# WKV token mixing followed by a top-2 mixture-of-experts layer

A Trainium2 kernel in raw Bass, and a series of changes to it. Each change is traced through the code, then its result is given.

The kernel normalises tokens in units of 512, forms exponentials and weighted context, transposes them on tensor, scans them with a decay on vector, and adds the quotient back to the input. Each unit is then routed: `rank_tokens` and `places` give every token two rows of `sorted_x`, gpsimd scatters normalised rows there, and pad rows fill each expert's last tile. `table_steps` builds a table of expert tiles per group, from which sync loads sorted tiles, tensor runs the gated expert matmuls, and sync stores the rows to `expert_y`. At the end gpsimd picks two rows per token and vector adds them, weighted, to the residual. Every engine has its own instruction list, and `wait` on marks (a semaphore and a count returned by `put`) orders the lists against each other.

## The inputs

The reference program's inputs, by name, type and shape:

~~~text
x: float32 [4, 1024, 1024]
ctx_2048: float32 [4, 1024, 1024]
L0_xattn_w: float32 [1024]
L0_xattn_u: float32 [1024]
L0_ffn_router_w: float32 [8, 1024]
L0_ffn_w1: float32 [8, 1024, 256]
L0_ffn_w2: float32 [8, 256, 1024]
L0_ffn_w3: float32 [8, 1024, 256]
~~~

## The kernel

This version passes the check below. Parts that the changes do not touch are left out, as marked.

~~~python
from contextlib import ExitStack
import concourse.bass as bass
from concourse import mybir
ALU = mybir.AluOpType
ACT = mybir.ActivationFunctionType
AX_X = mybir.AxisListType.X
F32 = mybir.dt.float32
BF16 = mybir.dt.bfloat16
I32 = mybir.dt.int32
U32 = mybir.dt.uint32
P = 128
EPS = 1e-5
U_CAP = 50.0
DMA = 16
class Signal:
    def __init__(self, handle):
        self.handle, self.count = handle, 0
class Streams:
    def __init__(self, engines):
        self.lists = {e: [] for e in engines}
        self.passed = {}
    def put(self, engine, instruction, signal=None, by=1):
        self.lists[engine].append((instruction, signal, by))
        if signal is None:
            return None
        signal.count += by
        return signal, signal.count
    def wait(self, engine, *marks):
        for mark in marks:
            if mark is None:
                continue
            signal, value = mark
            if self.passed.get((engine, signal), 0) < value:
                self.passed[engine, signal] = value
                self.lists[engine].append((None, signal, value))
    def emit(self, name, engine):
        for instruction, signal, number in self.lists[name]:
            if instruction is None:
                engine.wait_ge(signal.handle, number)
                continue
            made = instruction(engine)
            if signal is not None:
                made.then_inc(signal.handle, number)
def wkv_moe(nc, x, ctx, decay, bonus, router, w1, w2, w3, out):
    B, T, D = x.shape
    E, _, FF = w1.shape
    TOPK = 2
    TOKENS = B * T
    UNIT = 512
    UT = UNIT // P
    UNITS = TOKENS // UNIT
    PER_ROW = T // UNIT
    J = D // P
    GROUPS = 2
    GT = TOKENS // GROUPS
    GTILES = GT // P
    GUNITS = UNITS // GROUPS
    SPARE = E - 1
    KT = GT * TOPK // P + SPARE
    REGION = GT // P + 1
    GREG = E * REGION + SPARE
    FC = FF // P
# ... lines 63 to 66 left out
    sorted_x = nc.dram_tensor("sorted_x", [GROUPS * GREG * P, D], BF16, kind="Internal").ap()
    expert_y = [nc.dram_tensor(f"expert_y{g}", [KT * P, D], BF16, kind="Internal").ap() for g in range(GROUPS)]
    residual = nc.dram_tensor("residual", [TOKENS, D], F32, kind="Internal").ap()
    with ExitStack() as stack:
        def sb(name, shape, dt):
            return stack.enter_context(nc.sbuf_tensor(name, shape, dt))
        def sig(name):
            return Signal(stack.enter_context(nc.semaphore(name)))
        w13_sb = sb("w13_sb", [P, E * J * 2 * FF], BF16)
        w2_sb = sb("w2_sb", [P, E * FC * D], BF16)
        XUNITS, NSLOTS = 3, 6
        XSLOTS = XUNITS * UT
# ... lines 79 to 81 left out
        ND = 3
# ... lines 83 to 88 left out
        LATE = UT * D * 2 // (J * 2 * FF)
        x_third = w13_sb[:, (E - LATE) * J * 2 * FF:].bitcast(F32).rearrange("p (i d) -> p i d", i=UT)
        assert UNITS % XUNITS == XUNITS - 1
        def x_unit(u):
            k = u % XUNITS
            return x_third if k == XUNITS - 1 else x_sb[:, k * UT:(k + 1) * UT, :]
        def x_tile(t):
            return x_unit(t // UT)[:, t % UT, :]
        ident = sb("ident", [P, P], F32)
        ident_b = sb("ident_b", [P, P], BF16)
        before_b = sb("before_b", [P, P], BF16)
        ones_b = sb("ones_b", [P, P], BF16)
        eps_sb = sb("eps_sb", [P, 1], F32)
        router_t = sb("router_t", [P, J, R1], F32)
        router_sum = sb("router_sum", [P, E], F32)
        chan = sb("chan", [P, 2, J], F32)
# ... lines 105 to 125 left out
        iota_p = sb("iota_p", [P, E], F32)
        weight_sb = sb("weight_sb", [P, TOKENS // P, TOPK], F32)
        place_i = sb("place_i", [P, TOKENS // P, TOPK], I32)
        expert_sb = sb("expert_sb", [P, TOKENS // P, TOPK], F32)
        pad_f = sb("pad_f", [P, E], F32)
        pad_i = sb("pad_i", [P, GROUPS, E], I32)
        cnt_sb = sb("cnt_sb", [P, GROUPS, E], F32)
        table_i = sb("table_i", [P, GROUPS, 2, KT], I32)
        region_row = sb("region_row", [P, GROUPS, E], F32)
        TAB = (GTILES + 2) * E + 2 * E + 3 * KT + 2 * KT * E + 2 * E + GTILES + (E + 1) * GTILES * TOPK
        tab = sb("tab", [P, TAB], F32)
        XS, YB, PICKS = 8, 4, NSLOTS // TOPK
        ek_b = ek_odd[:, :].bitcast(BF16)
        xs_sb = ek_b[:, 0:XS * D].rearrange("p (s c t) -> p s c t", s=XS, c=J)
        y_sb = ek_b[:, XS * D:(XS + YB) * D].rearrange("p (s d) -> p s d", s=YB)
        num_b = num_sb[:, :, :].rearrange("p a b -> p (a b)").bitcast(BF16)
        silu_sb, h_sb, ht_sb = (num_b[:, i * 2 * FF:(i + 1) * 2 * FF].rearrange("p (s f) -> p s f", s=2)
                                for i in (2, 3, 4))
        pick_sb = xn_sb.rearrange("p (s k) d -> p s k d", k=TOPK)
        scan_f = scan_sb[:, :, :, :].rearrange("p a b c -> p (a b c)")
        res_slots = [ek_odd[:, (XS + YB) * D // 2 + i * D:(XS + YB) * D // 2 + (i + 1) * D] for i in range(2)]
        res_slots += [scan_f[:, 0:D], scan_f[:, D:2 * D], x1t_sb[:, :, :].rearrange("p a b -> p (a b)"),
                      den_sb[:, 0:2, :].rearrange("p a b -> p (a b)")]
        CB = len(res_slots)
        bank = [stack.enter_context(nc.psum_tensor(f"bank{i}", [P, 512], F32)) for i in range(8)]
# ... lines 151 to 173 left out
        s_pick = [sig(f"s_pick{i}") for i in range(PICKS)]
        s_out = [sig(f"s_out{i}") for i in range(8)]
        s_sum = sig("s_sum")
        S = Streams(("sync", "gpsimd", "scalar", "vector", "tensor"))
        put, wait = S.put, S.wait
        def diagonal(tile, compare, fill):
            made = put("gpsimd", lambda g: g.memset(tile[:, :], 1.0 - fill), s_const)
            wait("gpsimd", made)
            return put("gpsimd", lambda g: g.affine_select(
                out=tile[:, :], in_=tile[:, :], compare_op=compare, fill=fill, base=0,
                pattern=[[-1, P]], channel_multiplier=1), s_const)
        put("gpsimd", lambda g: g.memset(xn_sb[:, 0, :], 0.0), s_const)
        put("gpsimd", lambda g: g.memset(eps_sb[:, :], EPS), s_const)
        put("gpsimd", lambda g: g.memset(ones_b[:, :], 1.0), s_const)
        put("gpsimd", lambda g: g.memset(router_t[:, :, E:R1], 1.0), s_const)
        put("gpsimd", lambda g: g.memset(before_cnt[:, 0, :], 0.0), s_const)
        ones_f = x1t_sb[:, 0, 0:P]
        put("gpsimd", lambda g: g.memset(ones_f, 1.0), s_const)
        put("gpsimd", lambda g: g.iota(iota_e[:, :], pattern=[[1, E]], base=0, channel_multiplier=0,
                                       allow_small_or_imprecise_dtypes=True), s_const)
        put("gpsimd", lambda g: g.iota(iota_p[:, :], pattern=[[REGION * P, E]], base=0, channel_multiplier=1,
                                       allow_small_or_imprecise_dtypes=True), s_const)
        diagonal(ident, ALU.not_equal, 1.0)
        diagonal(ident_b, ALU.not_equal, 1.0)
# ... lines 198 to 208 left out
        small_in = put("scalar", lambda a: a.dma_start(router_rows, router[:, :]), s_setup_dma, DMA)
        wait("tensor", const, small_in)
        for j in range(J):
            put("tensor", lambda t, j=j: t.transpose(ps_small[:, j * E:(j + 1) * E],
                                                     router_rows[:, j * P:(j + 1) * P], ident[0:E, 0:E]))
        turned = put("tensor", lambda t: t.transpose(ps_b[:, 0:2 * J], rows, ident[0:2 * J, 0:2 * J]),
                     s_setup_pe)
        wait("vector", const, turned)
        router_in = put("vector", lambda v: v.tensor_copy(
            router_t[:, :, 0:E], ps_small[:, 0:J * E].rearrange("p (j e) -> p j e", j=J)), s_setup_dve)
        put("vector", lambda v: v.tensor_copy(
            chan[:, :, :], ps_b[:, 0:2 * J].rearrange("p (s j) -> p s j", s=2)), s_setup_dve)
        wait("vector", (s_setup_dve, s_setup_dve.count))
        put("vector", lambda v: v.tensor_scalar(chan_k[:, 2, :], chan[:, 1, :], 0.0, -1.0, ALU.max, ALU.mult),
            s_setup_dve)
# ... lines 224 to 230 left out
        decay_k, bonus_k, shift_k, scale_k = (chan_k[:, n, :] for n in range(4))
        wait("tensor", router_in)
        for j in range(J):
            summed = put("tensor", lambda t, j=j: t.matmul(ps_small[:, 0:E], ones_f, router_t[:, j, 0:E],
                                                           start=(j == 0), stop=(j == J - 1)),
                         s_setup_pe if j == J - 1 else None)
        wait("vector", summed)
        router_summed = put("vector", lambda v: v.tensor_copy(router_sum[:, :], ps_small[:, 0:E]), s_setup_dve)
        wait("vector", chan_ready)
        for g in range(GROUPS):
            regions = put("gpsimd", lambda q, g=g: q.iota(
                region_row[:, g, :], pattern=[[REGION * P, E]], base=g * GREG * P, channel_multiplier=0,
                allow_small_or_imprecise_dtypes=True), s_const)
        wait("vector", regions)
        wait("sync", const)
        zeroed = None
        for g in range(GROUPS):
            for t in range(SPARE):
                row = (g * GREG + E * REGION + t) * P
                zeroed = put("sync", lambda s, row=row: s.dma_start(sorted_x[row:row + P, :], xn_sb[:, 0, :]),
                             s_zero, DMA)
        w13 = w13_sb[:, :].rearrange("p (e c f) -> p e c f", e=E, c=J)
        w2v = w2_sb[:, :].rearrange("p (e c d) -> p e c d", e=E, c=FC)
        def load_w13(e, part):
            w = (w1, w3)[part]
            return put("gpsimd", lambda g: g.dma_start(
                w13[:, e, :, part * FF:(part + 1) * FF], w[e].rearrange("(c p) f -> p c f", p=P)), s_w13, DMA)
        def load_w2(e):
            return put("gpsimd", lambda g, e=e: g.dma_start(
                w2v[:, e, :, :], w2[e].rearrange("(c p) d -> p c d", p=P)), s_w2, DMA)
        x_in, v_in, stat, nrm, nmr, e_in, ev_in = {}, {}, {}, {}, {}, {}, {}
        te, tv, tx, den, num, inv, ym, x1t, x1m, routed_pe = {}, {}, {}, {}, {}, {}, {}, {}, {}, {}
        carried, scanned, added, spilled, squared, xn_m, scattered, copied_scores, route = (
            {}, {}, {}, {}, {}, {}, {}, {}, {})
        TENSOR_ADDS = (1, 2, 3, 6)
        N = UNITS * J
        def load_x(t):
            wait("sync", spilled.get(t // UT - XUNITS), xn_m.get(t - XSLOTS))
            x_in[t] = put("sync", lambda s: s.dma_start(x_tile(t), x_rows[t * P:(t + 1) * P, :]),
                          s_x[t % XSLOTS], DMA)
        def load_ctx(t):
            u, i = divmod(t, UT)
            wait("sync", tv.get((u - 2) * J + J - 1))
            v_in[t] = put("sync", lambda s: s.dma_start(ek_all[u % 2][:, 1, i, :], ctx_rows[t * P:(t + 1) * P, :]),
                          s_v[t % (2 * UT)], DMA)
        def first_norm(t):
            k = t % XSLOTS
            wait("vector", x_in[t], nmr.get(t - XSLOTS), nrm.get(t - XSLOTS))
            for h in range(2):
                mark = put("vector", lambda v, h=h: v.bn_stats(stats[:, t % 2, 6 * h:6 * h + 6],
                                                               x_tile(t)[:, h * 512:(h + 1) * 512]), s_stats)
            wait("vector", mark)
            stat[t] = put("vector", lambda v: v.bn_aggr(mv[:, k, :], stats[:, t % 2, :]), s_stats)
        def first_std(t):
            k = t % XSLOTS
            wait("scalar", stat[t], const, nmr.get(t - XSLOTS))
            mark = put("scalar", lambda a: a.activation(norm1[:, k, 0:1], mv[:, k, 1:2], ACT.Ln,
                                                        bias=eps_sb[:, 0:1]), s_norm1)
# ... lines 289 to 294 left out
        def half(h):
            return slice(h * D // 2, (h + 1) * D // 2)
        def exponential(t, h):
            u, i, k = t // UT, t % UT, t % XSLOTS
            wait("scalar", nmr[t], tv.get((u - 2) * J + J - 1))
            e_in[t, h] = put("scalar", lambda a: a.activation(
                ek_all[u % 2][:, 0, i, half(h)], x_tile(t)[:, half(h)], ACT.Exp,
                bias=norm1[:, k, 2:3], scale=norm1[:, k, 1:2]), s_exp)
        def weigh_ctx(t, h, engine="gpsimd", signal=s_ev):
            u, i = divmod(t, UT)
            wait(engine, e_in[t, h], v_in[t])
            buf = ek_all[u % 2]
            ev_in[t, h] = put(engine, lambda g: g.tensor_tensor(
                buf[:, 1, i, half(h)], buf[:, 0, i, half(h)], buf[:, 1, i, half(h)], ALU.mult), signal)
        def turn(n):
            u, j = divmod(n, J)
            buf = ek_all[u % 2]
            for part, (dst, marks, free, done, s) in enumerate((
                    (ps_e, e_in, den.get(n - 1), te, s_te), (ps_v[n % 2], ev_in, num.get(n - 2), tv, s_tv))):
                wait("tensor", const, free)
                if j % (J // 2) == 0:
                    wait("tensor", *(marks[u * UT + i, j // (J // 2)] for i in range(UT)))
                for i in range(UT):
                    done[n] = put("tensor", lambda t, i=i, dst=dst, part=part: t.transpose(
                        dst[:, i * P:(i + 1) * P], buf[:, part, i, j * P:(j + 1) * P], ident[:, :]),
                        s if i == UT - 1 else None)
        def turn_x(n):
            u, j = divmod(n, J)
            wait("tensor", x1t.get(n - 2))
            for i in range(UT):
                tx[n] = put("tensor", lambda t, i=i: t.matmul(
                    ps_x[n % 2][:, i * P:(i + 1) * P], x_unit(u)[:, i, j * P:(j + 1) * P], ident[:, :],
                    is_transpose=True, start=(i == 0), stop=(i == UT - 1 and not on_tensor(n)),
                    skip_group_check=True), s_tx if i == UT - 1 else None)
        def scan_exp(n):
            if (n // J) % PER_ROW:
                carried[n] = put("vector", lambda v: v.tensor_copy(
                    scan_sb[:, n % 2, :, 0:1], state[:, n % J, :].unsqueeze(2)), s_scan)
            scan(n, 0, ps_e, te[n])
        def scan(n, part, src, turned_m):
            j, first = n % J, (n // J) % PER_ROW == 0
            sums = scan_sb[:, n % 2, part, :]
            wait("vector", turned_m, carried.get(n))
            if first:
                put("vector", lambda v: v.tensor_copy(sums[:, 0:1], src[:, 0:1]), s_scan)
            scanned[n, part] = put("vector", lambda v: v.tensor_tensor_scan(
                out=sums[:, 1:UNIT + 1], data0=decay_k[:, j:j + 1].to_broadcast([P, UNIT]), data1=src[:, :],
                initial=0.0 if first else sums[:, 0:1], op0=ALU.mult, op1=ALU.add), s_scan)
        def add_bonus(n, part, src, dst, signal):
            j = n % J
            wait("vector", scanned[n, part])
            return put("vector", lambda v: v.scalar_tensor_tensor(
                out=dst[:, n % ND, :], in0=src[:, :], scalar=bonus_k[:, j:j + 1],
                in1=scan_sb[:, n % 2, part, 0:UNIT], op0=ALU.mult, op1=ALU.add), signal)
        def make_den(n):
            wait("vector", ym.get(n - ND))
            den[n] = add_bonus(n, 0, ps_e, den_sb, s_den)
            scan(n, 1, ps_v[n % 2], tv[n])
        def make_num(n):
            wait("vector", added.get(n - ND))
            num[n] = add_bonus(n, 1, ps_v[n % 2], num_sb, s_num)
            if (n // J) % PER_ROW < PER_ROW - 1:
                put("vector", lambda v: v.tensor_copy(
                    state[:, n % J, :].unsqueeze(2), scan_sb[:, n % 2, :, UNIT:UNIT + 1]), s_scan)
        def divide(n):
            j = n % J
            wait("scalar", den[n])
            mark = put("scalar", lambda a: a.activation(den_sb[:, n % ND, :], den_sb[:, n % ND, :], ACT.Ln,
                                                        scale=scale_k[:, j:j + 1]), s_log)
            wait("scalar", mark)
            inv[n] = put("scalar", lambda a: a.activation(den_sb[:, n % ND, :], den_sb[:, n % ND, :], ACT.Exp,
                                                          bias=shift_k[:, j:j + 1], scale=-1.0), s_inv)
        def quotient(n):
            wait("gpsimd", inv[n], num[n])
            ym[n] = put("gpsimd", lambda g: g.tensor_tensor(num_sb[:, n % ND, :], num_sb[:, n % ND, :],
                                                            den_sb[:, n % ND, :], ALU.mult), s_y)
        def on_tensor(n):
            return (n + 2) % J in TENSOR_ADDS
        def add_residual(n):
            wait("vector", tx[n], ym[n], routed_pe.get(n - 2), router_summed, summed)
            x1t[n] = added[n] = put("vector", lambda v: v.tensor_tensor(
                x1t_sb[:, n % 2, :], ps_x[n % 2][:, :], num_sb[:, n % ND, :], ALU.add), s_x1t)
        def accumulate(n):
            wait("tensor", ym[n])
            added[n] = put("tensor", lambda t: t.matmul(
                ps_x[n % 2][:, :], ident[:, :], num_sb[:, n % ND, :], start=False, stop=True,
                skip_group_check=True), s_sum_xy)
        def keep_sum(n):
            wait("scalar", added[n], routed_pe.get(n - 2), summed)
            x1t[n] = put("scalar", lambda a: a.activation(x1t_sb[:, n % 2, :], ps_x[n % 2][:, :], ACT.Copy),
                         s_x1t_act)
        def turn_back(n):
            u, j = divmod(n, J)
            wait("tensor", x1t[n], x1m.get(n - 1))
            if j == 0:
                wait("tensor", copied_scores.get(u - 1))
            for i in range(UT):
                put("tensor", lambda t, i=i: t.matmul(
# ... lines 393 to 398 left out
        def keep_x1(n):
            u, j = divmod(n, J)
            wait("scalar", routed_pe[n])
            x1m[n] = put("scalar", lambda a: a.activation(
                x_unit(u)[:, :, j * P:(j + 1) * P],
                ps_b[:, :].rearrange("p (i c) -> p i c", i=UT), ACT.Copy), s_x1)
        def spill(u):
            wait("sync", x1m[u * J + J - 1])
            spilled[u] = put("sync", lambda s: s.dma_start(
                residual[u * UNIT:(u + 1) * UNIT, :].rearrange("(i p) d -> p i d", p=P), x_unit(u)),
                s_spill[u % 2], DMA)
        def second_mean(u):
            wait("vector", routed_pe[u * J + J - 1], xn_m.get((u - 1) * UT + UT - 1))
            copied_scores[u] = put("vector", lambda v: v.tensor_copy(
                sc_sb[:, :, :], ps_score[:, 0:UT * R1].rearrange("p (i e) -> p i e", i=UT)), s_route)
            wait("vector", copied_scores[u])
            route["mean", u] = put("vector", lambda v: v.tensor_scalar(negmean[:, :], sc_sb[:, :, E], -1.0 / D,
                                                                       None, ALU.mult), s_route)
        def square(t):
            u, i = divmod(t, UT)
            wait("scalar", x1m[u * J + J - 1], route["mean", u], *scattered.get(t - NSLOTS, ()))
            if t < NSLOTS:
                wait("scalar", zeroed)
            squared[t] = put("scalar", lambda a: a.activation(
                xn_sb[:, t % NSLOTS, :], x_tile(t), ACT.Square, bias=negmean[:, i:i + 1],
                accum_out=sumsq[:, i:i + 1]), s_norm2)
        def second_std(u):
            wait("scalar", squared[u * UT + UT - 1], route.get(("soft", u - 1)))
            mark = put("scalar", lambda a: a.activation(norm2[:, 0, :], sumsq[:, :], ACT.Ln, scale=1.0 / D,
                                                        bias=eps_sb[:, 0:1]), s_norm2)
            wait("scalar", mark)
            route["std", u] = put("scalar", lambda a: a.activation(norm2[:, 1, :], norm2[:, 0, :], ACT.Exp,
                                                                   scale=-0.5), s_norm2)
            wait("vector", route["std", u])
            route["nmr", u] = put("vector", lambda v: v.tensor_tensor(norm2[:, 2, :], negmean[:, :], norm2[:, 1, :],
                                                                      ALU.mult), s_nmr2)
        def best_two(u):
            wait("vector", route["mean", u])
            for i in range(UT):
                mark = put("vector", lambda v, i=i: v.scalar_tensor_tensor(
# ... lines 439 to 470 left out
        def rank_tokens(u):
            wait("tensor", route["mask", u], route.get(("place", u - 1)), router_summed,
                 route.get(("counted", u // GUNITS - 1)))
            for i in range(UT):
# ... lines 475 to 481 left out
        def normed_row(t):
            u, i = divmod(t, UT)
            wait("scalar", route["nmr", u], squared[t])
            xn_m[t] = put("scalar", lambda a: a.activation(
                xn_sb[:, t % NSLOTS, :], x_tile(t), ACT.Identity, bias=norm2[:, 2, i:i + 1],
                scale=norm2[:, 1, i:i + 1]), s_xn)
        def score_gap(u):
            wait("vector", route["std", u])
            mark = put("vector", lambda v: v.tensor_tensor(gap[:, 0, :], top[:, :, 1], top[:, :, 0], ALU.subtract),
                       s_soft)
            wait("vector", mark)
            mark = put("vector", lambda v: v.tensor_tensor(gap[:, 0, :], gap[:, 0, :], norm2[:, 1, :], ALU.mult),
                       s_soft)
            wait("scalar", mark)
            route["exp", u] = put("scalar", lambda a: a.activation(gap[:, 1, :], gap[:, 0, :], ACT.Exp), s_norm2)
        def places(u):
            g, t0 = u // GUNITS, u * UT
            wait("vector", route["rank", u])
            mark = put("vector", lambda v: v.tensor_tensor(
                place[:, :, :], ps_small[:, 0:UT * E].rearrange("p (i e) -> p i e", i=UT),
                region_row[:, g, :].unsqueeze(1).to_broadcast([P, UT, E]), ALU.add), s_route)
            route["place", u] = mark
            wait("vector", mark)
            for k in range(TOPK):
                mark = put("vector", lambda v, k=k: v.tensor_tensor(
                    picked[:, k, :, :], chosen[:, k, :, :], place[:, :, :], ALU.mult), s_route)
            wait("vector", mark)
            mark = put("vector", lambda v: v.tensor_reduce(
                place_f[:, :, :], picked[:, :, :, :].rearrange("p k i e -> p (k i) e"), AX_X, ALU.add), s_route)
            wait("vector", mark)
            route["rows", u] = put("vector", lambda v: v.tensor_copy(
                place_i[:, t0:t0 + UT, :], place_f[:, :, :].rearrange("p k i -> p i k")), s_route)
        def weights(u):
            t0 = u * UT
            wait("vector", route["exp", u])
            mark = put("vector", lambda v: v.tensor_scalar(gap[:, 2, :], gap[:, 1, :], 1.0, None, ALU.add), s_soft)
            wait("vector", mark)
            mark = put("vector", lambda v: v.reciprocal(gap[:, 0, :], gap[:, 2, :]), s_soft)
            wait("vector", mark)
            put("vector", lambda v: v.tensor_copy(weight_sb[:, t0:t0 + UT, 0], gap[:, 0, :]), s_soft)
            route["soft", u] = put("vector", lambda v: v.tensor_tensor(
                weight_sb[:, t0:t0 + UT, 1], gap[:, 0, :], gap[:, 1, :], ALU.mult), s_soft)
        def scatter(t, k):
            wait("gpsimd", route["rows", t // UT], xn_m[t])
            scattered[t] = (put("gpsimd", lambda q: q.indirect_dma_start(
                out=sorted_x, out_offset=bass.IndirectOffsetOnAxis(ap=place_i[:, t, k:k + 1], axis=0),
                in_=xn_sb[:, t % NSLOTS, :], in_offset=None), s_scatter[t % NSLOTS], DMA),)
        def count_group(g):
            u = (g + 1) * GUNITS - 1
            wait("tensor", route["place", u], route["mask", u])
            route["total", g] = put("tensor", lambda t: t.matmul(
                ps_small[:, 0:E], ones_b[:, :], before_cnt[:, GTILES, :], start=True, stop=True), s_total)
            wait("vector", route["total", g])
            route["counted", g] = put("vector", lambda v: v.tensor_copy(cnt_sb[:, g, :], ps_small[:, 0:E]), s_table)
            wait("vector", route["counted", g])
            mark = put("vector", lambda v: v.scalar_tensor_tensor(
                out=pad_f[:, :], in0=cnt_sb[:, g, :], scalar=float(g * GREG * P), in1=iota_p[:, :],
                op0=ALU.add, op1=ALU.add), s_table)
            wait("vector", mark)
            route["pad rows", g] = put("vector", lambda v: v.tensor_copy(pad_i[:, g, :], pad_f[:, :]), s_table)
        def pad_expert(g, e):
            t = (g + 1) * GTILES - 1
            wait("gpsimd", route["pad rows", g], xn_m[t])
            route["pad", g] = put("gpsimd", lambda q: q.indirect_dma_start(
                out=sorted_x, out_offset=bass.IndirectOffsetOnAxis(ap=pad_i[:, g, e:e + 1], axis=0),
                in_=xn_sb[:, t % NSLOTS, :], in_offset=None), s_pad, DMA)
            if e == E - 1:
                scattered[t] = scattered[t] + (route["pad", g],)
        def group_scattered(g):
            last = (g + 1) * GTILES
            return [scattered[t][0] for t in range(last - NSLOTS, last)]
        def table_steps(g):
            M = REGION - 1
            o = [0]
            def space(shape):
                size = 1
                for s in shape:
                    size *= s
                a = tab[:, o[0]:o[0] + size]
                o[0] += size
                return a.rearrange("p (a b) -> p a b", b=shape[-1]) if len(shape) > 1 else a
            steps, over, tiles, upto, one, kk, past, prod, row, exp_ = (
                space((M,)), space((E, M)), space((E,)), space((E,)), space((E,)), space((KT,)),
                space((KT, E)), space((KT, E)), space((KT,)), space((KT,)))
            C = GTILES * TOPK
            move, same, shift = space((E,)), space((C, E)), space((C,))
            assert o[0] <= TAB
            made = []
            def constants():
                wait("gpsimd", route.get(("table", g - 1)), route["counted", g])
                put("gpsimd", lambda q: q.iota(steps, pattern=[[P, M]], base=0, channel_multiplier=0,
                                               allow_small_or_imprecise_dtypes=True), s_const)
                put("gpsimd", lambda q: q.memset(one, 1.0), s_const)
                made.append(put("gpsimd", lambda q: q.iota(kk, pattern=[[1, KT]], base=0, channel_multiplier=0,
                                                           allow_small_or_imprecise_dtypes=True), s_const))
            rows_i = place_i[:, g * GTILES:(g + 1) * GTILES, :].rearrange("p t k -> p (t k)")
            group_experts = expert_sb[:, g * GTILES:(g + 1) * GTILES, :].rearrange("p t k -> p (t k)")
            arithmetic = [
                lambda v: v.tensor_tensor(over, cnt_sb[:, g, :].unsqueeze(2).to_broadcast([P, E, M]),
                                          steps.unsqueeze(1).to_broadcast([P, E, M]), ALU.is_gt),
                lambda v: v.tensor_reduce(tiles, over, AX_X, ALU.add),
                lambda v: v.tensor_tensor_scan(out=upto, data0=one, data1=tiles, initial=0.0,
                                               op0=ALU.mult, op1=ALU.add),
                lambda v: v.tensor_tensor(past, kk.unsqueeze(2).to_broadcast([P, KT, E]),
                                          upto.unsqueeze(1).to_broadcast([P, KT, E]), ALU.is_ge),
                lambda v: v.tensor_reduce(exp_, past, AX_X, ALU.add),
                lambda v: v.tensor_tensor(move, upto, tiles, ALU.subtract),
                lambda v: v.scalar_tensor_tensor(out=move, in0=move, scalar=float(P), in1=region_row[:, g, :],
                                                 op0=ALU.mult, op1=ALU.subtract),
                lambda v: v.tensor_tensor(same, group_experts.unsqueeze(2).to_broadcast([P, C, E]),
                                          iota_e[:, :].unsqueeze(1).to_broadcast([P, C, E]), ALU.is_equal),
                lambda v: v.tensor_tensor(same, same, move.unsqueeze(1).to_broadcast([P, C, E]), ALU.mult),
                lambda v: v.tensor_reduce(shift, same, AX_X, ALU.add),
                lambda v: v.tensor_scalar(tiles, tiles, -1.0, float(REGION), ALU.mult, ALU.add),
                lambda v: v.tensor_tensor(prod, past, tiles.unsqueeze(1).to_broadcast([P, KT, E]), ALU.mult),
                lambda v: v.tensor_reduce(row, prod, AX_X, ALU.add),
                lambda v: v.tensor_tensor(row, row, kk, ALU.add),
                lambda v: v.tensor_scalar(table_i[:, g, 0, :], row, float(P), float(g * GREG * P),
                                          ALU.mult, ALU.add),
                lambda v: v.tensor_scalar(table_i[:, g, 1, :], exp_, float(E - 1), None, ALU.min)]
            def step(fn):
                wait("vector", made[0])
                route["table", g] = put("vector", fn, s_table)
                wait("vector", route["table", g])
            def shift_rows():
                wait("vector", *group_scattered(g))
                route["shifted", g] = put("vector", lambda v: v.tensor_tensor(rows_i, rows_i, shift, ALU.add),
                                          s_table)
            return [constants] + [lambda fn=fn: step(fn) for fn in arithmetic] + [shift_rows]
        xs_in, hm, sm, gm, htm, htcm, ypm, yam, ydm, yout = {}, {}, {}, {}, {}, {}, {}, {}, {}, {}
        W13_E, W2_E = J * 2 * FF, FC * D
        KTS = KT * GROUPS
        AHEAD = XS - 2
        UP_BANKS, TURN_BANKS = (ps_e, ps_v[0]), (ps_v[1], ps_x[0])
        DOWN_BANKS = (ps_b, ps_x[1]), (ps_score, ps_small)
        ROUTED = 3
        def all_of(signal):
            return signal, signal.count
        def down_banks(k):
            return DOWN_BANKS[k % 2 if k >= ROUTED else 0]
        def row_of(engine, k):
            g, kk = divmod(k, KT)
            return engine.value_load(table_i[0:1, g, 0, kk:kk + 1], min_val=0,
                                     max_val=(GROUPS * GREG - 1) * P)
        def load_sorted(k):
            g = k // KT
            wait("sync", route["table", g], route["pad", g], *group_scattered(g), zeroed, tv[N - 1], hm.get(k - XS))
            xs_in[k] = put("sync", lambda s: s.dma_start_transpose(
                out=xs_sb[:, k % XS, :, :], in_=sorted_x[bass.ds(row_of(s, k), P), :]), s_xs[k % XS], DMA)
        expert_of = {}
        def gate_up(k):
            g, kk = divmod(k, KT)
            wait("tensor", route["table", g], *map(all_of, (s_w13, s_w2)), xs_in[k], num[N - 1], gm.get(k - 2))
            for c in range(J):
                def go(t, c=c):
                    if c == 0:
                        expert_of[k] = t.value_load(table_i[0:1, g, 1, kk:kk + 1], min_val=0, max_val=E - 1)
                    return t.matmul(UP_BANKS[k % 2][:, :], xs_sb[:, k % XS, c, :],
                                    w13_sb[:, bass.ds(expert_of[k] * W13_E + c * 2 * FF, 2 * FF)],
                                    start=(c == 0), stop=(c == J - 1))
                hm[k] = put("tensor", go, s_h if c == J - 1 else None)
        def gate(k):
            wait("scalar", hm[k], gm.get(k - 2), added[N - 3], added[N - 2])
            sm[k] = put("scalar", lambda a: a.activation(silu_sb[:, k % 2, :], UP_BANKS[k % 2][:, 0:FF], ACT.Silu), s_silu)
            wait("vector", sm[k], htm.get(k - 2))
            gm[k] = put("vector", lambda v: v.tensor_tensor(h_sb[:, k % 2, :], silu_sb[:, k % 2, :],
                                                            UP_BANKS[k % 2][:, FF:2 * FF], ALU.mult), s_gate)
        def turn_h(k):
            wait("tensor", gm[k], htcm.get(k - 2), x1t[N - 2])
            dst = TURN_BANKS[k % 2][:, :].bitcast(BF16)
            for c in range(FC):
# ... lines 653 to 657 left out
        def down(k):
            banks, former = down_banks(k), k - 1 if k < ROUTED else k - 2
            wait("tensor", htcm[k], x1m[N - 1], x1t[N - 1], yam.get(former), ydm.get(former))
            if k == ROUTED:
                wait("tensor", route["counted", GROUPS - 1], copied_scores[UNITS - 1])
            for half in range(2):
                for c in range(FC):
# ... lines 665 to 673 left out
        def store_rows(k):
            wait("sync", yam[k], ydm[k])
            yout[k] = put("sync", lambda s: s.dma_start(
                expert_y[k // KT][k % KT * P:(k % KT + 1) * P, :], y_sb[:, k % YB, :]),
                          s_yout[k % YB], DMA)
        res_in, picks, sums_m, outs = {}, {}, {}, {}
        KEPT = (UNITS - 2) * UT
        def res_slot(t):
            return res_slots[t % CB] if t < KEPT else x_tile(t)
        def load_residual(t):
            if t < KEPT:
                wait("sync", num[N - 1], ym[N - 1], routed_pe[N - 1], *spilled.values(), outs.get(t - CB))
                res_in[t] = put("sync", lambda s: s.dma_start(res_slot(t), residual[t * P:(t + 1) * P, :]),
                                s_res[t % CB], DMA)
        def pick(t):
            g = t // GTILES
            wait("gpsimd", *(yout[k] for k in range((g + 1) * KT - YB, (g + 1) * KT)), sums_m.get(t - PICKS),
                 route["shifted", g])
            if t < PICKS:
                wait("gpsimd", *group_scattered(GROUPS - 1), route["pad", GROUPS - 1])
            for k in range(TOPK):
                picks[t] = put("gpsimd", lambda q, k=k: q.indirect_dma_start(
                    out=pick_sb[:, t % PICKS, k, :], out_offset=None, in_=expert_y[g],
                    in_offset=bass.IndirectOffsetOnAxis(ap=place_i[:, t, k:k + 1], axis=0)), s_pick[t % PICKS], DMA)
        def add_rows(t):
            wait("vector", picks[t], res_in.get(t))
            if t == KEPT:
                wait("vector", *(xn_m[t] for t in range(KEPT, TOKENS // P)))
            for k in range(TOPK):
                sums_m[t] = put("vector", lambda v, k=k: v.scalar_tensor_tensor(
                    out=res_slot(t), in0=pick_sb[:, t % PICKS, k, :], scalar=weight_sb[:, t, k:k + 1],
                    in1=res_slot(t), op0=ALU.mult, op1=ALU.add), s_sum)
                wait("vector", sums_m[t])
            wait("scalar", sums_m[t])
            slot = t % CB if t < KEPT else CB + t % 2
            outs[t] = put("scalar", lambda a: a.dma_start(out_rows[t * P:(t + 1) * P, :], res_slot(t)),
                          s_out[slot], DMA)
# ... lines 711 to 722 left out
        NORMED = (7, 7, 8, 9)
        SCATTERS = {j: 1 for j in range(8, 16)}
        PADS = {j: 1 for j in range(12, 12 + E)}
        def finish(u, j):
# ... lines 727 to 735 left out
            if j == 6:
                rank_tokens(u)
                square(t0 + 3)
                second_std(u)
                score_gap(u)
                places(u)
            for i, at in enumerate(NORMED):
                if j == at:
                    normed_row(t0 + i)
            if j == 7:
                if u % GUNITS == GUNITS - 1:
                    count_group(u // GUNITS)
                weights(u)
            for _ in range(SCATTERS.get(j, 0)):
                i, k = divmod(dispatched.setdefault(("scatters", u), 0), TOPK)
                scatter(t0 + i, k)
                dispatched["scatters", u] += 1
            if u % GUNITS == GUNITS - 1:
                for _ in range(PADS.get(j, 0)):
# ... lines 755 to 768 left out
        for t in range(UT):
            load_ctx(t)
        for t in range(UT, 2 * UT):
            load_x(t)
        for t in range(UT, 2 * UT):
            load_ctx(t)
        for t in range(2 * UT, 3 * UT):
            load_x(t)
        for t in range(UT):
            first_norm(t)
            first_std(t)
            exponential(t, 0)
        for h in range(2):
# ... lines 782 to 788 left out
        late = [(e, part) for e in range(E - LATE) for part in range(2)]
        table = []
        last_weights = [lambda e=e: load_w2(e) for e in range(3)]
        last_weights += [lambda e=e, part=part: load_w13(e, part) for e in range(E - LATE, E) for part in range(2)]
        last_weights += [lambda e=e: load_w2(e) for e in range(3, E)]
        LATE_LOADS = (1, 2, 1, 2, 1, 2, 1, 2)
        FLUSH = 4
        for n in range(N + FLUSH):
            u, j = divmod(n, J)
            if n < N:
                turn(n)
                scan_exp(n)
            if u >= 1 and j == 3:
# ... lines 802 to 833 left out
            if late and n >= 2:
                load_w13(*late.pop(0))
            if u == UNITS - 1:
                wait("gpsimd", tv[u * J - 1])
                if j >= 2:
                    wait("gpsimd", xn_m[(UNITS - 2) * UT - 1], spilled[UNITS - 3])
                for _ in range(LATE_LOADS[j]):
                    last_weights.pop(0)()
            if n == (GUNITS + 1) * J:
                table = table_steps(0)
            if table:
                table.pop(0)()
            if n == N:
                for k in range(AHEAD):
# ... lines 848 to 850 left out
        for m in range(FLUSH - 1, KTS + 3):
# ... lines 852 to 864 left out
            if c >= 0 and not odd and c < GTILES:
                pick(c)
            if c >= 1 and not odd and c - 1 < GTILES:
                add_rows(c - 1)
                load_residual(c - 1 + CB)
        for t in range(GTILES, TOKENS // P):
            pick(t)
            if t > GTILES:
                add_rows(t - 1)
                load_residual(t - 1 + CB)
        add_rows(TOKENS // P - 1)
        for s in (*s_out, *s_yout, *s_spill, *s_scatter, s_pad, s_zero):
            wait("sync", (s, s.count))
        block = stack.enter_context(nc.Block())
        block.sync(lambda e: S.emit("sync", e))
        block.gpsimd(lambda e: S.emit("gpsimd", e))
        block.scalar(lambda e: S.emit("scalar", e))
        block.vector(lambda e: S.emit("vector", e))
        block.tensor(lambda e: S.emit("tensor", e))
_INS = ['x', 'ctx_2048', 'L0_xattn_w', 'L0_xattn_u', 'L0_ffn_router_w', 'L0_ffn_w1', 'L0_ffn_w2', 'L0_ffn_w3']
def kernel(**inputs):
# ... lines 886 to 891 left out
    for name in _INS:
        a = _np.ascontiguousarray(inputs[name])
        arrays[f"in_{name}_dram"] = a
        args.append(nc.dram_tensor(f"in_{name}_dram", a.shape, _mybir.dt.from_np(a.dtype), kind="ExternalInput").ap())
    out = nc.dram_tensor("out_0_dram", inputs['x'].shape, _mybir.dt.float32, kind="ExternalOutput").ap()
# ... lines 897 to 900 left out
~~~

## The check

Each version is built for the chip and then run in the instruction-level simulator with its race detector on. The run must end, and the outputs must be finite and agree with the reference within bounds. A version can fail by a data race (a PSUM bank conflict among them), a semaphore race, a deadlock, NaN or inf, wrong values, a read of memory that it has not written, or a refusal by the build. The simulator fills memory that was never written with NaN and refuses most reads of bytes that still belong to an earlier tile.

## Change 1, to the kernel above

This one passes the check and is taken as given; a later change starts from it.

~~~diff
--- before.py
+++ after.py
@@ -615,8 +615,6 @@
         UP_BANKS, TURN_BANKS = (ps_e, ps_v[0]), (ps_v[1], ps_x[0])
         DOWN_BANKS = (ps_b, ps_x[1]), (ps_score, ps_small)
         ROUTED = 3
-        def all_of(signal):
-            return signal, signal.count
         def down_banks(k):
             return DOWN_BANKS[k % 2 if k >= ROUTED else 0]
         def row_of(engine, k):
@@ -631,7 +629,7 @@
         expert_of = {}
         def gate_up(k):
             g, kk = divmod(k, KT)
-            wait("tensor", route["table", g], *map(all_of, (s_w13, s_w2)), xs_in[k], num[N - 1], gm.get(k - 2))
+            wait("tensor", route["table", g], *weights_in, xs_in[k], num[N - 1], gm.get(k - 2))
             for c in range(J):
                 def go(t, c=c):
                     if c == 0:
@@ -792,6 +790,7 @@
         last_weights += [lambda e=e, part=part: load_w13(e, part) for e in range(E - LATE, E) for part in range(2)]
         last_weights += [lambda e=e: load_w2(e) for e in range(3, E)]
         LATE_LOADS = (1, 2, 1, 2, 1, 2, 1, 2)
+        weights_in = []
         FLUSH = 4
         for n in range(N + FLUSH):
             u, j = divmod(n, J)
~~~

## Change 2, to the kernel above

~~~diff
--- before.py
+++ after.py
@@ -560,11 +560,12 @@
                 a = tab[:, o[0]:o[0] + size]
                 o[0] += size
                 return a.rearrange("p (a b) -> p a b", b=shape[-1]) if len(shape) > 1 else a
-            steps, over, tiles, upto, one, kk, past, prod, row, exp_ = (
-                space((M,)), space((E, M)), space((E,)), space((E,)), space((E,)), space((KT,)),
-                space((KT, E)), space((KT, E)), space((KT,)), space((KT,)))
             C = GTILES * TOPK
-            move, same, shift = space((E,)), space((C, E)), space((C,))
+            steps, tiles, upto, one, kk, past, row, exp_, move, shift, products = (
+                space((M,)), space((E,)), space((E,)), space((E,)), space((KT,)), space((KT, E)), space((KT,)),
+                space((KT,)), space((E,)), space((C,)), space((KT * E,)))
+            over, same, prod = (products[:, 0:n * m].rearrange("p (a b) -> p a b", b=m)
+                                for n, m in ((E, M), (C, E), (KT, E)))
             assert o[0] <= TAB
             made = []
             def constants():
~~~

The change lays `over`, `same` and `prod` of `table_steps` over one shared space, `products`, of `KT * E` elements, where each had its own. Two things are to be checked: whether each of `over`, `same` and `prod` has had its last read before the next one is written, and whether `products` is large enough for the views of `E * M` and `C * E` elements.

`arithmetic` is a list of sixteen vector steps, and `step` follows each with `wait("vector", route["table", g])`, so every step starts with its predecessor complete. `over` is written by step 1 and read by step 2, into `tiles`. `same` is written by step 8, scaled in place by step 9 and read by step 10, into `shift`. `prod` is written by step 12 and read by step 13, into `row`. The lifetimes 1–2, 8–10 and 12–13 do not meet. `past`, which step 12 reads while it writes `prod`, and `shift`, which `shift_rows` reads later, keep spaces of their own. In the next group, `step` waits on `made[0]`, which gpsimd puts after waiting on `route.get(("table", g - 1))`.

`M` is `REGION - 1`, which is `GTILES`, and `C` is `2 * GTILES`, while `KT` is `2 * GTILES + SPARE`. So `KT * E` exceeds both `E * M` and `C * E`. Each view is written whole before its reduction. The spaces sum to `3 * GTILES + 4 * E + KT * (3 + 2 * E)`, which is below `TAB` by `3 * E * GTILES + 2 * E`, so the assertion holds.

Verdict: it passes the check.

Result: the version passed the check.

## Change 3, on top of change 1

~~~diff
--- before.py
+++ after.py
@@ -615,6 +615,8 @@
         UP_BANKS, TURN_BANKS = (ps_e, ps_v[0]), (ps_v[1], ps_x[0])
         DOWN_BANKS = (ps_b, ps_x[1]), (ps_score, ps_small)
         ROUTED = 3
+        def all_of(signal):
+            return signal, signal.count
         def down_banks(k):
             return DOWN_BANKS[k % 2 if k >= ROUTED else 0]
         def row_of(engine, k):
@@ -837,7 +839,7 @@
                 if j >= 2:
                     wait("gpsimd", xn_m[(UNITS - 2) * UT - 1], spilled[UNITS - 3])
                 for _ in range(LATE_LOADS[j]):
-                    last_weights.pop(0)()
+                    weights_in.append(last_weights.pop(0)())
             if n == (GUNITS + 1) * J:
                 table = table_steps(0)
             if table:
~~~

The change appends the mark of each load popped from `last_weights` to `weights_in`, on which `gate_up` waits, and defines `all_of` again without a caller. Two things are to be checked: whether `weights_in` reaches the final counts of `s_w13` and `s_w2` before `gate_up` reads it, and whether each lower count waited on is reached by a determinate set of DMAs.

`last_weights` is popped in the eight steps of the last unit, twelve calls by `LATE_LOADS`, and each call's mark joins the list. The last `load_w13` mark is 2E loads of 16, or 32E, and the last `load_w2` mark is 16E. `gate_up`, which needs `num[N - 1]`, unpacks them, so both totals are waited on.

`wait` emits every mark above what the engine has passed, and the marks rise, so tensor also gets a wait for each lower count. The early loads bring `s_w13` to 32(E − LATE); the late ones add 16, 32, 48 and so on. Three `load_w2` calls come first, so `LATE_LOADS[3]`, which is 2, pops the second and third late loads back to back, and `load_w13` contains no `wait`.

The Trainium skill's page "DMA: Bandwidth & Descriptors" says that DMAs in flight on one semaphore can fill each other's count. The increments of a late load after the second, up to the last one, which brings the count to 32E, can therefore meet the wait meant for the second. That wait has no determinate source, which is a semaphore race. The lower `s_w2` marks of the `load_w2` calls after those first three have the same form. On a chip the later waits for 32E and 16E would still protect the matmuls.

Verdict: it fails with a semaphore race.

Result: the version failed with a semaphore race.

~~~text
SemaphoreRace: PE (I-8216) waits for semaphore $162 s_w13 >= 224, which can be met by Pool (I-2276) (incremented it to 224) and also by Pool (I-2284) (incremented it to 256): on hardware the wait may pass after either.
~~~

## Change 4, on top of change 2

~~~diff
--- before.py
+++ after.py
@@ -95,6 +95,7 @@
         def x_tile(t):
             return x_unit(t // UT)[:, t % UT, :]
         ident = sb("ident", [P, P], F32)
+        zero_b = sb("zero_b", [P, D], BF16)
         ident_b = sb("ident_b", [P, P], BF16)
         before_b = sb("before_b", [P, P], BF16)
         ones_b = sb("ones_b", [P, P], BF16)
@@ -132,7 +133,7 @@
         cnt_sb = sb("cnt_sb", [P, GROUPS, E], F32)
         table_i = sb("table_i", [P, GROUPS, 2, KT], I32)
         region_row = sb("region_row", [P, GROUPS, E], F32)
-        TAB = (GTILES + 2) * E + 2 * E + 3 * KT + 2 * KT * E + 2 * E + GTILES + (E + 1) * GTILES * TOPK
+        TAB = GTILES * (1 + TOPK) + 4 * E + KT * (3 + 2 * E)
         tab = sb("tab", [P, TAB], F32)
         XS, YB, PICKS = 8, 4, NSLOTS // TOPK
         ek_b = ek_odd[:, :].bitcast(BF16)
@@ -182,7 +183,7 @@
             return put("gpsimd", lambda g: g.affine_select(
                 out=tile[:, :], in_=tile[:, :], compare_op=compare, fill=fill, base=0,
                 pattern=[[-1, P]], channel_multiplier=1), s_const)
-        put("gpsimd", lambda g: g.memset(xn_sb[:, 0, :], 0.0), s_const)
+        put("gpsimd", lambda g: g.memset(zero_b[:, :], 0.0), s_const)
         put("gpsimd", lambda g: g.memset(eps_sb[:, :], EPS), s_const)
         put("gpsimd", lambda g: g.memset(ones_b[:, :], 1.0), s_const)
         put("gpsimd", lambda g: g.memset(router_t[:, :, E:R1], 1.0), s_const)
@@ -242,13 +243,6 @@
                 region_row[:, g, :], pattern=[[REGION * P, E]], base=g * GREG * P, channel_multiplier=0,
                 allow_small_or_imprecise_dtypes=True), s_const)
         wait("vector", regions)
-        wait("sync", const)
-        zeroed = None
-        for g in range(GROUPS):
-            for t in range(SPARE):
-                row = (g * GREG + E * REGION + t) * P
-                zeroed = put("sync", lambda s, row=row: s.dma_start(sorted_x[row:row + P, :], xn_sb[:, 0, :]),
-                             s_zero, DMA)
         w13 = w13_sb[:, :].rearrange("p (e c f) -> p e c f", e=E, c=J)
         w2v = w2_sb[:, :].rearrange("p (e c d) -> p e c d", e=E, c=FC)
         def load_w13(e, part):
@@ -416,14 +410,14 @@
                                                                        None, ALU.mult), s_route)
         def square(t):
             u, i = divmod(t, UT)
-            wait("scalar", x1m[u * J + J - 1], route["mean", u], *scattered.get(t - NSLOTS, ()))
-            if t < NSLOTS:
-                wait("scalar", zeroed)
+            wait("scalar", x1m[u * J + J - 1], route["mean", u], scattered.get(t - NSLOTS))
             squared[t] = put("scalar", lambda a: a.activation(
                 xn_sb[:, t % NSLOTS, :], x_tile(t), ACT.Square, bias=negmean[:, i:i + 1],
                 accum_out=sumsq[:, i:i + 1]), s_norm2)
         def second_std(u):
             wait("scalar", squared[u * UT + UT - 1], route.get(("soft", u - 1)))
+            if u == UNITS - 1:
+                put("scalar", lambda a: a.preload_act_table_set("natural_log_exp_and_others"))
             mark = put("scalar", lambda a: a.activation(norm2[:, 0, :], sumsq[:, :], ACT.Ln, scale=1.0 / D,
                                                         bias=eps_sb[:, 0:1]), s_norm2)
             wait("scalar", mark)
@@ -523,9 +517,9 @@
                 weight_sb[:, t0:t0 + UT, 1], gap[:, 0, :], gap[:, 1, :], ALU.mult), s_soft)
         def scatter(t, k):
             wait("gpsimd", route["rows", t // UT], xn_m[t])
-            scattered[t] = (put("gpsimd", lambda q: q.indirect_dma_start(
+            scattered[t] = put("gpsimd", lambda q: q.indirect_dma_start(
                 out=sorted_x, out_offset=bass.IndirectOffsetOnAxis(ap=place_i[:, t, k:k + 1], axis=0),
-                in_=xn_sb[:, t % NSLOTS, :], in_offset=None), s_scatter[t % NSLOTS], DMA),)
+                in_=xn_sb[:, t % NSLOTS, :], in_offset=None), s_scatter[t % NSLOTS], DMA)
         def count_group(g):
             u = (g + 1) * GUNITS - 1
             wait("tensor", route["place", u], route["mask", u])
@@ -540,16 +534,13 @@
             wait("vector", mark)
             route["pad rows", g] = put("vector", lambda v: v.tensor_copy(pad_i[:, g, :], pad_f[:, :]), s_table)
         def pad_expert(g, e):
-            t = (g + 1) * GTILES - 1
-            wait("gpsimd", route["pad rows", g], xn_m[t])
+            wait("gpsimd", route["pad rows", g])
             route["pad", g] = put("gpsimd", lambda q: q.indirect_dma_start(
                 out=sorted_x, out_offset=bass.IndirectOffsetOnAxis(ap=pad_i[:, g, e:e + 1], axis=0),
-                in_=xn_sb[:, t % NSLOTS, :], in_offset=None), s_pad, DMA)
-            if e == E - 1:
-                scattered[t] = scattered[t] + (route["pad", g],)
+                in_=zero_b[:, :], in_offset=None), s_pad, DMA)
         def group_scattered(g):
             last = (g + 1) * GTILES
-            return [scattered[t][0] for t in range(last - NSLOTS, last)]
+            return [scattered[t] for t in range(last - NSLOTS, last)]
         def table_steps(g):
             M = REGION - 1
             o = [0]
@@ -691,7 +682,7 @@
             wait("gpsimd", *(yout[k] for k in range((g + 1) * KT - YB, (g + 1) * KT)), sums_m.get(t - PICKS),
                  route["shifted", g])
             if t < PICKS:
-                wait("gpsimd", *group_scattered(GROUPS - 1), route["pad", GROUPS - 1])
+                wait("gpsimd", *group_scattered(GROUPS - 1))
             for k in range(TOPK):
                 picks[t] = put("gpsimd", lambda q, k=k: q.indirect_dma_start(
                     out=pick_sb[:, t % PICKS, k, :], out_offset=None, in_=expert_y[g],
@@ -773,6 +764,12 @@
             load_x(t)
         for t in range(UT, 2 * UT):
             load_ctx(t)
+        wait("sync", const)
+        for g in range(GROUPS):
+            row = (g * GREG + E * REGION) * P
+            zeroed = put("sync", lambda s, row=row: s.dma_start(
+                sorted_x[row:row + SPARE * P, :].rearrange("(s p) d -> p s d", p=P),
+                zero_b[:, :].unsqueeze(1).to_broadcast([P, SPARE, D])), s_zero, DMA)
         for t in range(2 * UT, 3 * UT):
             load_x(t)
         for t in range(UT):
~~~

The change takes zeros and pad rows from a new tile, `zero_b`, merges and moves the zeroing DMAs, shrinks `TAB`, preloads an activation table set, and drops waits in `square`, `pad_expert` and `pick`. Two things are to be checked: whether `zero_b` is filled before every DMA that reads it, and whether every reuse of `xn_sb` stays ordered after its earlier readers without the dropped waits.

The memset of `zero_b` adds one to `s_const`. `diagonal(ident, ...)` then does `wait("gpsimd", made)`, whose count includes that memset, so whatever gpsimd issues later, `pad_expert` included, finds `zero_b` filled. The zeroing DMAs stand behind `wait("sync", const)`, the mark that also guards tensor's first use of `ident`, and `ident` is finished only after that gpsimd wait. The tile is new in this diff, which shows all its uses: one memset and two kinds of read.

Slot `t % NSLOTS` of `xn_sb` is written by `square` and `normed_row` and read by the tile's two scatters. `square` waits on `scattered.get(t - NSLOTS)`, the second scatter's mark on that slot's own semaphore; it counts 32 per tile, so both reads are done. The dropped waits covered zeroing and pad DMAs, which now read `zero_b`. The first three picks, which write over `xn_sb` through `pick_sb`, still wait on six marks, one per slot.

`load_sorted` keeps `zeroed` and `route["pad", g]` for the rows themselves. The new `TAB` equals the sum of the spaces, and the table preload touches no buffer.

Verdict: it passes the check.

Result: the version passed the check.

## Change 5, to the kernel above

~~~diff
--- before.py
+++ after.py
@@ -739,13 +739,16 @@
                 second_std(u)
                 score_gap(u)
                 places(u)
+                if u == UNITS - 1:
+                    weights(u)
             for i, at in enumerate(NORMED):
                 if j == at:
                     normed_row(t0 + i)
             if j == 7:
                 if u % GUNITS == GUNITS - 1:
                     count_group(u // GUNITS)
-                weights(u)
+                if u < UNITS - 1:
+                    weights(u)
             for _ in range(SCATTERS.get(j, 0)):
                 i, k = divmod(dispatched.setdefault(("scatters", u), 0), TOPK)
                 scatter(t0 + i, k)
@@ -873,7 +876,7 @@
                 add_rows(t - 1)
                 load_residual(t - 1 + CB)
         add_rows(TOKENS // P - 1)
-        for s in (*s_out, *s_yout, *s_spill, *s_scatter, s_pad, s_zero):
+        for s in (*s_out, *s_yout, *s_spill, *s_scatter, s_pad):
             wait("sync", (s, s.count))
         block = stack.enter_context(nc.Block())
         block.sync(lambda e: S.emit("sync", e))
~~~

The change issues `weights` for the last unit at `j == 6`, right after `places`, instead of at `j == 7`, and leaves `s_zero` out of the final waits on sync. Two things are to be checked: whether `route["exp", u]` can be reached without anything that vector issues after its wait in `weights`, and whether the DMAs that signal `s_zero` are known to be complete before the kernel ends.

At `j == 6` the calls end with `second_std`, `score_gap`, `places`, `weights`. `score_gap` puts the Exp on scalar and keeps its mark as `route["exp", u]`. Its inputs are two vector operations on `gap`, put before `places`, and `route["std", u]`, put by `second_std`. A mark exists only once its `put` has been made, so each wait ahead of the Exp on scalar names an instruction put before `weights`. When vector stops in `weights`, nothing behind that wait is needed, and no circle can close.

`weights` works on `gap` and its own columns of `weight_sb`. `places` works on `place`, `picked`, `place_f` and `place_i`, and `count_group`, which now follows, on `cnt_sb`, `pad_f` and `pad_i`, so the new order disturbs no operand.

The zeroing loop puts `GROUPS * SPARE` DMAs of 16, and `zeroed` is the mark of the last, 32 times `SPARE`, a count that needs every one of them landed. `load_sorted` waits on it on sync before the loads that `gate_up` needs through `xs_in[k]`. Sync has thus passed that count, and `Streams.wait` would emit nothing for the removed entry.

Verdict: it passes the check.

Result: the version passed the check.
